# Causal attention layers with layer norm and a top-two expert network

A Trainium2 kernel in raw Bass, and a series of changes to it. Each change is traced through the code, then its result is given.

The kernel carries B sequences through three attention phases; an item is one sequence in one phase, and each step of the pipeline is cut into four slots k = 0 to 3. Every engine has its own slot function, which works on several items at different stages: PE forms scores once in max_bank for the row maxima and once in exp_bank for the exponentials, DVE reduces and normalises, ACT evaluates exp and evacuates PSUM, Pool applies the causal selection. Some PSUM banks are shared: mid_bank holds the transposed maxima and the values, post_bank the output transposes, the projection, the router logits and the ranks. Between the two runs of steps the routed rows pass through DRAM to the expert jobs. Counting semaphores such as max_ps, max_done, mT_sb, v_sb and res order the engines, also where two of them would only meet in one PSUM bank.

## The inputs

The reference program's inputs, by name, type and shape:

~~~text
L0_attn_x: float32 [16, 256, 128]
L0_attn_w_qkv: float32 [128, 384]
L0_attn_w_out: float32 [128, 128]
L0_attn_b_out: float32 [128]
L0_ffn_ln1_w: float32 [2, 128]
L0_ffn_ln1_b: float32 [2, 128]
L0_ffn_ln2_w: float32 [2, 128]
L0_ffn_ln2_b: float32 [2, 128]
L0_ffn_wq: float32 [2, 128, 128]
L0_ffn_wk: float32 [2, 128, 128]
L0_ffn_wv: float32 [2, 128, 128]
L0_ffn_wo: float32 [2, 128, 128]
L0_ffn_bq: float32 [2, 128]
L0_ffn_bk: float32 [2, 128]
L0_ffn_bv: float32 [2, 128]
L0_ffn_bo: float32 [2, 128]
L0_ffn_gate_w: float32 [2, 128, 8]
L0_ffn_gate_b: float32 [2, 8]
L0_ffn_e_w1: float32 [2, 8, 128, 512]
L0_ffn_e_b1: float32 [2, 8, 512]
L0_ffn_e_w2: float32 [2, 8, 512, 128]
L0_ffn_e_b2: float32 [2, 8, 128]
~~~

## The kernel

This version passes the check below. Parts that the changes do not touch are left out, as marked.

~~~python
from contextlib import ExitStack
import numpy as np
import concourse.bass as bass
from concourse import mybir
ALU = mybir.AluOpType
ACT = mybir.ActivationFunctionType
AX = mybir.AxisListType
F32 = mybir.dt.float32
BF16 = mybir.dt.bfloat16
I32 = mybir.dt.int32
U32 = mybir.dt.uint32
P = 128
H = 16
HD = P // H
HG = 4
NG = H // HG
E = 8
TOP = 2
EPS = 1e-5
SCALE = float(HD) ** -0.5
TWO_ONES = float(np.array([0x3F803F80], np.uint32).view(np.float32)[0])
MASKED = -1e30
TERM = [(0, 0), (0, 1), (0, 2), (1, 0), (1, 1), (2, 0)]
TERMS = len(TERM)
ROWS = TERMS * HD
SHIFT = P - 2
SPREAD = 4
NPRE, NRSTD, NRES, NSPLIT = 4, 4, 14, 3
STACK_DMAS = TERMS
NTOP, NPLACE = 6, 7
def need(eng, sem, value):
    if isinstance(value, int) and value <= 0:
        return
    eng.wait_ge(sem, value)
def build(nc, x_in, w_qk, w_v, w_o, b_qk, b_v, b_o, ln1, ln2, gate_w, gate_b, e_w1, e_b1, e_w2, e_b2, out):
    B, T, D = x_in.shape
    assert D == P and T == 2 * P and B % 2 == 0 and B >= 10
    L, _, _, DFF = e_w1.shape
    FC = DFF // P
    NT = B * 2
    MAXJ = B
    JOBS = TOP * B + E
    REG = (MAXJ + 1) * T
    pe, act, dve, pool, sp = nc.tensor, nc.scalar, nc.vector, nc.gpsimd, nc.sync
    with ExitStack() as ctx:
        def sb(name, shape, dt=F32):
            return ctx.enter_context(nc.sbuf_tensor(name, shape, dt))
        def sem(name):
            return ctx.enter_context(nc.semaphore(name))
        bank = [ctx.enter_context(nc.psum_tensor(f"bank{i}", [P, 512], F32)) for i in range(8)]
        max_bank, exp_bank = bank[0:2], bank[2:4]
        pv_bank, pre_bank, mid_bank, post_bank = bank[4:8]
        v_bank, lg_bank = mid_bank[:, T:2 * T], post_bank[:, T:T + 2 * E]
        rank_bank, sum_bank = post_bank[:, T + 4 * E:T + 6 * E], post_bank[:, T + 6 * E:T + 7 * E]
        fold_bank = [pv_bank[:, n * P:(n + 1) * P] for n in range(3)]
        x_all = sb("x_all", [P, NT, P])
        f_all = sb("f_all", [P, NT, P])
        hT_all = sb("hT_all", [P, NT * P])
        wqk_s = sb("wqk_s", [P, 3, 2, P])
        wv_s = sb("wv_s", [P, 3, P])
        wo_s = sb("wo_s", [P, 3, P])
        bqk_s = sb("bqk_s", [P, 3, 2])
        bv_s = sb("bv_s", [P, 3, P])
        bo_s = sb("bo_s", [P, 3, P])
        ln1_s = sb("ln1_s", [P, 3, 2])
        ln2_s = sb("ln2_s", [P, L, 2])
        gw_s = sb("gw_s", [P, L, E])
        gb_s = sb("gb_s", [P, L, E])
        w1_s = sb("w1_s", [P, E, DFF])
        w2_s = sb("w2_s", [P, E, FC, P])
        b1_s = sb("b1_s", [P, L, E, FC])
        ident = sb("ident", [P, P])
        identb = sb("identb", [P, P], BF16)
        maskneg = sb("maskneg", [P, HG, P], BF16)
        ones = sb("ones", [P, P])
        power = sb("power", [P, 2])
        iota_e = sb("iota_e", [P, E])
        pre_st = sb("pre_st", [P, 2, 6])
        pre_mv = sb("pre_mv", [P, 2, 2, 2])
        pre_r = sb("pre_r", [P, 2, 2])
        xn = sb("xn", [P, 2, 2, P])
        xT = sb("xT", [P, 2, T])
        qkf = sb("qkf", [P, 2, T])
        rest = sb("rest", [P, 2, T])
        parts = sb("parts", [P, 2, 2, 3, T], BF16)
        stack = sb("stack", [P, 2, H, 2, T], BF16)
        vaug = sb("vaug", [P, 2, 2, H, 32])
        negm = sb("negm", [P, 2, 2, HG])
        mparts = sb("mparts", [P, 2, 2, 2, HG], BF16)
        mT = sb("mT", [2 * HG, 2, T], BF16)
        prob1 = sb("prob1", [P, 2, HG, P])
# ... lines 92 to 149 left out
        x_routed = nc.dram_tensor("x_routed", [E * REG + T, P], F32, kind="Internal").ap()
        y_routed = nc.dram_tensor("y_routed", [JOBS * T, P], F32, kind="Internal").ap()
        const_ok, waited = sem("const_ok"), sem("waited")
        vconst_ok, qstack_ok, kstack_ok = sem("vconst_ok"), sem("qstack_ok"), sem("kstack_ok")
        x_first, x_rest = sem("x_first"), sem("x_rest")
# ... lines 155 to 181 left out
        SMALL, LATER = 5 * 16, 7 * 16
# ... lines 183 to 185 left out
            def __init__(self, v, par, phase):
                self.v, self.par, self.phase = v, par, phase
                self.b = v - phase * B
        def item(step, d):
            n, par, phase, lo, hi = step
            if isinstance(n, int):
                v = n + d
                return Item(v, v % 2, v // B) if lo <= v < hi else None
            return Item(n + d, (par + d) % 2, phase)
        def step_phase(step):
            n, par, phase, lo, hi = step
            return 2 if lo == 2 * B else 1
        def group(step, k, lag):
            d, g = divmod(k - lag, NG)
            return item(step, d), g
        def run_steps(eng, slot, lo, hi):
            def peeled(a, b):
                for n in range(a, b):
                    for k in range(NG):
                        slot((n, n % 2, None, lo, hi), k)
# ... lines 206 to 215 left out
        def behind(slot, step, then):
            def both(at, k):
                slot(at, k)
                n = (at[0] - step) * NG + k if isinstance(at[0], int) else -1
                if 0 <= n < len(then):
                    then[n]()
            return both
        def alone(eng):
            eng.sem_inc(waited, 1)
        def unit(i, g, u):
            return 12 * i.v + 3 * g + u + 1
        def stack_ready(i):
            return 8 * STACK_DMAS * (i.v + (2 if i.par == 0 else 1))
        def rows_ready(i, g):
            return 32 * i.v + 16 * (g // 2 + 1)
        def pe_max(i, g, u):
            p0 = HG * g
            if g == 0 and u == 0:
                pe.wait_ge(stack_dma[i.par], stack_ready(i))
            need(pe, max_done, unit(i, g, u) - 2)
            bk = max_bank[(g + u) % 2]
            q, k = stack[0:SHIFT, i.par, :, 0], stack[0:SHIFT, i.par, :, 1]
            if u == 0:
                o = bk[:].rearrange("p (h k) -> p h k", h=HG)
                nc.tensor.matmul(o, identb[:], maskneg[:], start=True, stop=False, skip_group_check=True)
                for h in range(HG):
                    m = nc.tensor.matmul(o[:, h], q[:, p0 + h, 0:P], k[:, p0 + h, 0:P],
                                         start=False, stop=True, skip_group_check=True)
            else:
                o = bk[:].rearrange("p (h k) -> p h k", h=2)
                nc.tensor.matmul(o[:, :, P:T], identb[:], maskneg[:, 0:2], start=True, stop=False,
                                 skip_group_check=True)
                for h in range(2):
                    hh = p0 + 2 * (u - 1) + h
                    m = nc.tensor.matmul(o[:, h], q[:, hh, P:T], k[:, hh, :],
                                         start=False, stop=True, skip_group_check=True)
            m.then_inc(max_ps, 1)
        def pe_scores(i, g, u):
            p0 = HG * g
            if u == 0:
                pe.wait_ge(row_dma[g % 2], rows_ready(i, g))
            need(pe, exp_done, unit(i, g, u) - 2)
            bk = exp_bank[(g + u) % 2]
            q, k = stack[:, i.par, :, 0], stack[:, i.par, :, 1]
            if u == 0:
                for h in range(HG):
                    m = nc.tensor.matmul(bk[:, h * P:(h + 1) * P], k[:, p0 + h, P:T], q[:, p0 + h, P:T],
                                         start=True, stop=True)
            else:
                for h in range(2):
                    hh = p0 + 2 * (u - 1) + h
                    m = nc.tensor.matmul(bk[:, h * T:(h + 1) * T], k[:, hh, 0:P], q[:, hh, :],
                                         start=True, stop=True)
            m.then_inc(sT_ps, 1)
        def pe_values(i, g):
            G = 4 * i.v + g
            need(pe, v_sb, i.v + 1)
            pe.wait_ge(sel_done, 2 * G + 2)
            need(pe, ot_sb, G)
            for kb in range(2):
                for h in range(HG):
                    o = pv_bank[32 * h:32 * h + 32, kb * P:T]
                    w = vaug[:, i.par, kb, HG * g + h]
                    m = nc.tensor.matmul(o, w, (prob0, prob1)[kb][:, g % 2, h], start=kb == 0, stop=kb == 1,
                                         skip_group_check=True)
            m.then_inc(pv_ps, 1)
        def pe_max_T(i, g):
            G = 4 * i.v + g
            pe.wait_ge(negmax, 2 * G + 2)
            need(pe, mT_sb, G)
            o = mid_bank[0:2 * HG, 0:P].bitcast(BF16)
            for qb in range(2):
                m = nc.tensor.transpose(o[:, qb * P:(qb + 1) * P],
                                        mparts[:, g % 2, qb].rearrange("p a h -> p (a h)"), identb[:])
            m.then_inc(maxT_ps, 1)
# ... lines 291 to 296 left out
        def pe_qk(i):
            pe.wait_ge(xT_sb, i.v + 1)
            if i.v - 4 >= B if isinstance(i.v, int) else i.phase > 0:
                pe.wait_ge(hT_sb, i.v - 4 - B + 1)
            for t in range(2):
                m = nc.tensor.matmul(pre_bank[:, t * T:(t + 1) * T], wqk_s[:, i.phase, t], xT[:, i.par],
                                     start=True, stop=True)
            m.then_inc(qk_ps, 1)
        def pe_v(i):
            for j in range(2):
                m = nc.tensor.matmul(v_bank[:, j * P:(j + 1) * P], xT[:, i.par, j * P:(j + 1) * P],
                                     wv_s[:, i.phase], start=True, stop=True)
            m.then_inc(v_ps, 1)
        def pe_o1(i, qb):
            if qb == 0:
                pe.wait_ge(ot_sb, 4 * i.v + 4)
                need(pe, res, NRES * (i.v - 1) + 1)
            else:
                pe.wait_ge(attn_n, 4 * i.v + 2)
            for g in range(NG):
                m = nc.tensor.transpose(post_bank[:, g * P:(g + 1) * P], oT[:, i.par, g, qb * P:(qb + 1) * P],
                                        ident[:])
            m.then_inc(o1_ps, 1)
        def pe_o2(i):
            pe.wait_ge(attn_n, 4 * i.v + 4)
            for qb in range(2):
                m = nc.tensor.transpose(post_bank[:, qb * P:(qb + 1) * P], on[:, i.par, qb], ident[:])
            m.then_inc(o2_ps, 1)
        def pe_o3(i):
            pe.wait_ge(onT_sb, i.v + 1)
            for qb in range(2):
                m = nc.tensor.matmul(post_bank[:, qb * P:(qb + 1) * P], onT[:, i.par, qb * P:(qb + 1) * P],
                                     wo_s[:, i.phase], start=True, stop=True)
            m.then_inc(o3_ps, 1)
        def pe_hT(i):
            pe.wait_ge(res, NRES * i.v + NRES)
            end = (2 if i.v < 2 * B else 3) * B if isinstance(i.v, int) else None
            pe.wait_ge(qkf_sb, 4 * (min(i.v + 4, end) if end else i.v + 4))
            for j in range(2):
                m = nc.tensor.transpose(pre_bank[:, T + j * P:T + (j + 1) * P], hn[:, i.par, j], ident[:])
            m.then_inc(hT_ps, 1)
        def pe_logits(i):
            pe.wait_ge(hT_sb, i.v - B + 1)
            need(pe, lg_sb, i.v - B)
            for j in range(2):
                m = nc.tensor.matmul(lg_bank[:, j * E:(j + 1) * E], hT[:, i.par, j * P:(j + 1) * P],
                                     gw_s[:, 0], start=True, stop=True)
            m.then_inc(lg_ps, 1)
        def pe_rank(i):
            u = i.v - B
            pe.wait_ge(placed, NPLACE * u + 2)
            a = either[:].rearrange("p t e -> p (t e)")
            nc.tensor.matmul(rank_bank, before[:], a, start=True, stop=False, skip_group_check=True)
            nc.tensor.matmul(rank_bank[:, E:2 * E], onesb[:], either[:, 0], start=False, stop=True,
                             skip_group_check=True)
            nc.tensor.matmul(sum_bank, onesb[:], either[:, 0], start=True, stop=False, skip_group_check=True)
            nc.tensor.matmul(sum_bank, onesb[:], either[:, 1], start=False, stop=True,
                             skip_group_check=True).then_inc(rank_ps, 1)
        def pe_slot(step, k):
            first = item(step, -4)
            cur, nxt, nxt2, old, older, oldest = (item(step, d) for d in (0, 1, 2, -1, -2, -3))
            (ie, ge), (iv, gv), (im, gm) = group(step, k, 2), group(step, k, 3), group(step, k, 1)
            if cur:
                pe_max(cur, k, 0)
            if ie:
                pe_scores(ie, ge, 0)
            if k == 0 and nxt:
                pe_qk(nxt)
            if k == 3 and old:
                if oldest and oldest.phase == 1:
                    pe.wait_ge(lg_sb, oldest.v - B + 1)
                if first and first.phase == 1:
                    pe.wait_ge(placed, NPLACE * (first.v - B) + 4)
                pe_o1(old, 0)
            if im:
                if gm == 0:
                    pe.wait_ge(v_sb, im.v + 1)
                if gm == 2 and nxt:
                    pe.wait_ge(v_sb, nxt.v + 1)
                pe_max_T(im, gm)
            if cur:
                pe_max(cur, k, 1)
            if ie:
                pe_scores(ie, ge, 1)
            if k == 0 and older:
                pe_o2(older)
            if k == 3 and older and older.phase > 0:
                pe_hT(older)
            if cur:
                pe_max(cur, k, 2)
            if ie:
                pe_scores(ie, ge, 2)
            if iv:
                pe_values(iv, gv)
            if k == 0 and older:
                pe_o3(older)
            if k == 1 and older and oldest and oldest.phase == 1:
                pe.wait_ge(res, NRES * older.v + 1)
            if k == 1 and oldest and oldest.phase == 1:
                pe_logits(oldest)
            if k == 1 and first and first.phase == 1:
                pe_rank(first)
            if k == 2 and nxt:
                if im:
                    pe.wait_ge(mT_sb, 4 * im.v + gm + 1)
                pe_v(nxt)
            if k == 3 and older and older.phase > 0 and nxt2:
                pe.wait_ge(hT_sb, older.v - B + 1)
            if k == 3 and nxt2:
                pe_xT(nxt2)
            if k == 3 and old:
                pe_o1(old, 1)
        def act_exp(i, g, u):
            act.wait_ge(sT_ps, unit(i, g, u))
            if u == 0:
                need(act, pv_ps, 4 * i.v + g - 1)
            bk = exp_bank[(g + u) % 2]
            if u == 0:
                o, s = prob1[:, g % 2].rearrange("p h q -> p (h q)"), bk[:]
            else:
                o, s = prob0[:, g % 2, 2 * u - 2:2 * u].rearrange("p h q -> p (h q)"), bk[:]
            nc.scalar.activation(o, s, ACT.Exp, scale=SCALE).then_inc(exp_done, 1)
        def act_oT(i, g):
            act.wait_ge(pv_ps, 4 * i.v + g + 1)
            if g == 0:
                need(act, o1_ps, 2 * (i.v - 2) + 2)
            nc.scalar.copy(oT[:, i.par, g], pv_bank[:, 0:T]).then_inc(ot_sb, 1)
        def act_mT(i, g):
            act.wait_ge(maxT_ps, 4 * i.v + g + 1)
            need(act, row_dma[g % 2], rows_ready(i, g) - 16)
            nc.scalar.copy(mT[:, g % 2], mid_bank[0:2 * HG, 0:P].bitcast(BF16)).then_inc(mT_sb, 1)
        def act_qk(i, t):
            if t == 0:
# ... lines 430 to 432 left out
            for o in (qkf[:, t], parts[:, i.par, t, 0]):
                nc.scalar.activation(o, pre_bank[:, t * T:(t + 1) * T], ACT.Identity,
                                     bias=bqk_s[:, i.phase, t:t + 1]).then_inc(qkf_sb, 1)
        def act_values(i):
            act.wait_ge(v_ps, i.v + 1)
            need(act, pv_ps, 4 * (i.v - 2) + 4)
            if isinstance(i.v, int) and i.v == 0:
                act.wait_ge(kstack_ok, 2)
            nc.scalar.copy(vaug[:, i.par].rearrange("p j h c -> p (j h) c")[:, :, 0:HD],
                           v_bank.rearrange("p (s d) -> p s d", d=HD)).then_inc(v_sb, 1)
        def pe_fold_T():
            pe.wait_ge(later_ld, LATER)
            for n in range(3):
                m = nc.tensor.transpose(fold_bank[n], bv_s[:, n], ident[:])
            m.then_inc(fold_ps, 1)
        def act_fold():
            act.wait_ge(fold_ps, 1)
            for n in range(3):
                nc.scalar.copy(bvT[:, n], fold_bank[n]).then_inc(fold_sb, 1)
        def pe_fold():
            pe.wait_ge(fold_sb, 3)
            for n in range(3):
                m = nc.tensor.matmul(fold_bank[n], bvT[:, n], wo_s[:, n], start=True, stop=True)
            m.then_inc(fold_ps, 1)
        def dve_fold():
            dve.wait_ge(fold_ps, 2)
            for n in range(3):
                nc.vector.tensor_tensor(bo_s[:, n], fold_bank[n], bo_s[:, n], ALU.add).then_inc(bo_ok, 1)
        def act_part(i):
            act.wait_ge(split, NSPLIT * i.v + 1)
            nc.scalar.copy(parts[:, i.par, :, 1], rest[:]).then_inc(split, 1)
        def act_slot(step, k):
            cur, nxt, nxt2, old, older = (item(step, d) for d in (0, 1, 2, -1, -2))
            (ie, ge), (io, go), (im, gm) = group(step, k, 2), group(step, k, 4), group(step, k, 1)
            if k == 3 and nxt:
                act_values(nxt)
            if io:
                act_oT(io, go)
            if ie:
                act_exp(ie, ge, 0)
            if im:
                act_mT(im, gm)
            if k == 0 and nxt:
                act_qk(nxt, 0)
            if ie:
                act_exp(ie, ge, 1)
            if k == 1 and nxt:
                act_part(nxt)
            if k == 0 and older:
                act.wait_ge(o2_ps, older.v + 1)
                need(act, o3_ps, older.v - 1)
                nc.scalar.copy(onT[:, older.par], post_bank[:, 0:T]).then_inc(onT_sb, 1)
            if k == 3 and older and older.phase > 0:
                act.wait_ge(hT_ps, older.v - B + 1)
                if older.phase == 1:
                    need(act, lg_ps, older.v - B - 1)
                    rows = hT[:, older.par]
                else:
                    rows = hT_all[:, bass.ds(older.b * T, T)]
                nc.scalar.activation(rows, pre_bank[:, T:2 * T], ACT.Identity,
                                     scale=ln2_s[:, older.phase - 1, 0:1], bias=ln2_s[:, older.phase - 1, 1:2])\
                  .then_inc(hT_sb, 1)
            if ie:
                act_exp(ie, ge, 2)
            if k == 0 and nxt:
                act_qk(nxt, 1)
            if k == 3 and nxt2:
                act.wait_ge(xT_ps, nxt2.v + 1)
                need(act, v_ps, nxt2.v - 1)
                nc.scalar.activation(xT[:, nxt2.par], pre_bank[:, 0:T], ACT.Identity,
                                     scale=ln1_s[:, nxt2.phase, 0:1], bias=ln1_s[:, nxt2.phase, 1:2])\
                  .then_inc(xT_sb, 1)
        def dve_reduce(i, g, u):
            dve.wait_ge(max_ps, unit(i, g, u))
            if u == 0:
                need(dve, negmax, 2 * (4 * i.v + g) - 2)
            bk = max_bank[(g + u) % 2]
            if u == 0:
                o, s = negm[:, g % 2, 0], bk[:].rearrange("p (h k) -> p h k", h=HG)
            else:
                o, s = negm[:, g % 2, 1, 2 * u - 2:2 * u], bk[:].rearrange("p (h k) -> p h k", h=2)
            nc.vector.tensor_reduce(o, s, AX.X, ALU.max, negate=True).then_inc(max_done, 1)
        def dve_split_max(i, g):
            G = 4 * i.v + g
            dve.wait_ge(max_done, unit(i, g, 2))
            need(dve, maxT_ps, G - 1)
            nc.vector.tensor_copy(mparts[:, g % 2, :, 0], negm[:, g % 2]).then_inc(negmax, 1)
            dve.wait_ge(negmax, 2 * G + 1)
            nc.vector.tensor_tensor(mparts[:, g % 2, :, 1], negm[:, g % 2], mparts[:, g % 2, :, 0],
                                    ALU.subtract).then_inc(negmax, 1)
        def dve_norm(i, qb):
            dve.wait_ge(o1_ps, 2 * i.v + qb + 1)
            o = post_bank[:].rearrange("p (h c) -> p h c", c=32)
            need(dve, o2_ps, i.v - 1)
            nc.vector.reciprocal(rden[:, qb], o[:, :, HD]).then_inc(attn_n, 1)
            dve.wait_ge(attn_n, 4 * i.v + 2 * qb + 1)
            nc.vector.tensor_tensor(on[:, i.par, qb].rearrange("p (h d) -> p h d", d=HD), o[:, :, 0:HD],
                                    rden[:, qb].unsqueeze(2).to_broadcast([P, H, HD]),
                                    ALU.mult).then_inc(attn_n, 1)
        def dve_stats(src, st, s, base):
            need(dve, s, base)
            alone(dve)
            for j in range(2):
                nc.vector.bn_stats(st[:, j], src[j]).then_inc(s, 1)
        def dve_moments(st, mv, s, base):
            dve.wait_ge(s, base + 2)
            alone(dve)
            for j in range(2):
                nc.vector.bn_aggr(mv[:, j], st[:, j]).then_inc(s, 1)
        def tiles(t, i):
            return [t[:, bass.ds(2 * i.b + j, 1), :].rearrange("p a d -> p (a d)") for j in range(2)]
        def pair(t, i):
            return t[:, bass.ds(2 * i.b, 2), :]
        def dve_normal(dst, src, mv, r, s, last=1):
            for j in range(2):
                nc.vector.tensor_scalar(dst[j], src[j], mv[:, j, 0:1], r[:, j:j + 1],
                                        ALU.subtract, ALU.mult).then_inc(s, last if j else 1)
        def dve_residual(i):
# ... lines 551 to 555 left out
            if i.phase > 0:
                dve.wait_ge(res, base + 1)
                nc.vector.tensor_tensor(pair(f_all, i), pair(f_all, i), att[:, i.par], ALU.add).then_inc(res, 1)
        def summed(i):
            return NRES * i.v + (2 if i.phase > 0 else 1)
        def dve_residual_stats(i):
            src = tiles(f_all, i) if i.phase > 0 else [att[:, i.par, j] for j in range(2)]
            dve_stats(src, post_st, res, summed(i))
        def dve_residual_moments(i):
            need(dve, post_rstd, NRSTD * (i.v - 2) + 2)
            dve_moments(post_st, post_mv[:, i.par], res, summed(i))
# ... lines 567 to 571 left out
                    need(dve, hk_sb, i.v - B - 1)
                dve_normal([hn[:, i.par, j] for j in range(2)], tiles(f_all, i), post_mv[:, i.par],
                           post_r[:, i.par], res, NRES - 7)
            else:
                att_j = [att[:, i.par, j] for j in range(2)]
                dve_normal(att_j, att_j, post_mv[:, i.par], post_r[:, i.par], res)
        def dve_x(i):
            dve.wait_ge(res, NRES * i.v + 7)
            nc.vector.tensor_tensor(pair(x_all, i), pair(x_all, i), att[:, i.par], ALU.add).then_inc(res, 1)
        def dve_f(i):
            dve.wait_ge(post_rstd, NRSTD * i.v + NRSTD)
            dve_normal(tiles(f_all, i), tiles(x_all, i), mv2[:, i.par], r2[:, i.par], res)
        def dve_logits(i):
            dve.wait_ge(lg_ps, i.v - B + 1)
            need(dve, top, NTOP * (i.v - B))
            nc.vector.tensor_tensor(lgt[:], lg_bank.rearrange("p (j e) -> p j e", j=2),
                                    gb_s[:, 0:1].to_broadcast([P, 2, E]), ALU.add).then_inc(lg_sb, 1)
        def dve_top(i, piece):
            u = i.v - B
            at = NTOP * u
            if piece == 0:
                dve.wait_ge(lg_sb, u + 1)
                need(dve, top, at)
                alone(dve)
                for j in range(2):
                    nc.vector.max(out=mx[:, j], in_=lgt[:, j]).then_inc(top, 1)
            elif piece == 1:
                dve.wait_ge(top, at + 2)
                alone(dve)
                for j in range(2):
# ... lines 602 to 604 left out
            else:
                dve.wait_ge(top, at + 4)
                alone(dve)
                nc.vector.tensor_copy(expert_all[:, bass.ds(2 * i.b, 2)], mi[:, :, 0:TOP]).then_inc(top, 1)
        def dve_place(i, piece):
# ... lines 610 to 622 left out
            elif piece == 1:
                dve.wait_ge(placed, at + 1)
                need(dve, rank_ps, u)
                nc.vector.tensor_tensor(either[:], onehot[:, :, 0], onehot[:, :, 1], ALU.add).then_inc(placed, 1)
            elif piece == 2:
                dve.wait_ge(rank_ps, u + 1)
                nc.vector.tensor_tensor(places[:], rank_bank.rearrange("p (t e) -> p t e", t=2),
                                        counts[:].unsqueeze(1).to_broadcast([P, 2, E]), ALU.add)\
                  .then_inc(placed, 1)
                dve.wait_ge(placed, at + 3)
                nc.vector.tensor_tensor(counts[:], sum_bank, counts[:], ALU.add).then_inc(placed, 1)
            elif piece == 3:
                dve.wait_ge(placed, at + 4)
                for t in range(2):
                    m = nc.vector.tensor_tensor(picked[:, t], onehot[:, t],
                                                places[:, t:t + 1].to_broadcast([P, TOP, E]), ALU.mult)
                m.then_inc(placed, 1)
            elif piece == 4:
                dve.wait_ge(placed, at + 5)
                nc.vector.tensor_reduce(place, picked[:], AX.X, ALU.add).then_inc(placed, 1)
            else:
                dve.wait_ge(placed, at + 6)
                need(dve, x_sent[i.par], sent(i) - 16 * 2 * TOP)
                nc.vector.scalar_tensor_tensor(out=x_at[:, i.par], in0=expert, scalar=float(REG), in1=place,
                                               op0=ALU.mult, op1=ALU.add).then_inc(placed, 1)
        def sent(i):
            return 8 * 2 * TOP * (i.v - B + (2 if i.par == 0 else 1))
# ... lines 650 to 659 left out
        def fetched(i):
            return 8 * 2 * TOP * (i.v - 2 * B + (2 if i.par == 0 else 1))
        def dve_mean(i):
            dve.wait_ge(hT_sb, i.v - B + 1)
            nc.vector.tensor_reduce(hmean[:, bass.ds(i.b, 1)], hT_all[:, bass.ds(i.b * T, T)], AX.X,
                                    ALU.add).then_inc(lg_sb, 1)
        def dve_input(i):
            if i.phase == 0:
                dve.wait_ge(*((x_first, 16) if isinstance(i.v, int) and i.v < 4 else (x_rest, 16)))
            elif i.phase == 1:
                dve.wait_ge(res, NRES * (i.v - B) + NRES)
            else:
                dve.wait_ge(combined, 4 * (i.v - 2 * B) + 4)
            return tiles(x_all if i.phase == 0 else f_all, i)
        def dve_slot(step, k):
            cur, nxt, nxt2, old, older, oldest, first = (item(step, d) for d in (0, 1, 2, -1, -2, -3, -4))
            ranked, placing = oldest and oldest.phase == 1, first and first.phase == 1
            if cur:
                dve_reduce(cur, k, 0)
            if k == 0 and older:
                dve_norm(older, 1)
            if k == 0 and oldest and oldest.phase == 2:
                dve_mean(oldest)
            if k == 1 and older:
                dve_residual(older)
            if k == 2 and nxt2:
                dve_stats(dve_input(nxt2), pre_st, pre_stats, NPRE * nxt2.v)
            if k == 2 and older:
                dve_residual_moments(older)
# ... lines 689 to 737 left out
            if k == 3 and older and older.phase == 0:
                need(dve, post_rstd, NRSTD * (older.v - 2) + 4)
                dve_moments(st2, mv2[:, older.par], res, NRES * older.v + 8)
        def pool_rstd(mv, r, s, base, last=1):
            alone(pool)
            nc.gpsimd.tensor_scalar(r, mv[:, :, 1], EPS, None, ALU.add).then_inc(s, 1)
            pool.wait_ge(s, base + 1)
            nc.gpsimd.tensor_tensor(r, r, power[:], ALU.pow).then_inc(s, last)
        def pool_select(i, g, u):
            pool.wait_ge(exp_done, unit(i, g, 2 * u))
            alone(pool)
            t = prob1[:, g % 2] if u == 0 else prob0[:, g % 2, :, 0:P]
            nc.gpsimd.affine_select(out=t, in_=t, compare_op=ALU.is_ge, fill=0.0, base=0,
                                    pattern=[[0, HG], [1, P]], channel_multiplier=-1).then_inc(sel_done, 1)
        def pool_rest(i):
            base = NSPLIT * i.v
            pool.wait_ge(qkf_sb, 4 * i.v + 4)
            need(pool, split, base)
            alone(pool)
            nc.gpsimd.tensor_tensor(rest[:], qkf[:], parts[:, i.par, :, 0], ALU.subtract).then_inc(split, 1)
        def pool_part(i):
            pool.wait_ge(split, NSPLIT * i.v + 2)
            alone(pool)
            nc.gpsimd.tensor_tensor(parts[:, i.par, :, 2], rest[:], parts[:, i.par, :, 1],
                                    ALU.subtract).then_inc(split, 1)
# ... lines 763 to 771 left out
        def pool_fetch(i, n):
            u = i.v - 2 * B
            t, rank = divmod(n, TOP)
            if n == 0:
# ... lines 776 to 781 left out
                alone(pool)
                nc.gpsimd.tensor_copy(y_at[:, i.par], y_at_all[:, bass.ds(2 * i.b, 2)]).then_inc(fetch_at, 1)
                pool.wait_ge(fetch_at, u + 1)
                alone(pool)
# ... lines 786 to 789 left out
        def pool_slot(step, k):
# ... lines 791 to 798 left out
            if k == 0 and oldest and oldest.phase == 0:
                pool.wait_ge(res, NRES * oldest.v + 12)
                pool_rstd(mv2[:, oldest.par], r2[:, oldest.par], post_rstd, NRSTD * oldest.v + 2)
            if ie:
# ... lines 803 to 817 left out
            if k == 3 and oldest and oldest.phase == 1:
                pool.wait_ge(res, NRES * oldest.v + NRES)
                need(pool, x_sent[oldest.par], sent(oldest) - 16 * 2 * TOP)
                alone(pool)
                nc.gpsimd.tensor_copy(hk[:, oldest.par], hn[:, oldest.par]).then_inc(hk_sb, 1)
        def term_rows(t):
            first = t % SPREAD + (t // SPREAD) * SPREAD * HD
            return slice(first, first + SPREAD * (HD - 1) + 1, SPREAD)
# ... lines 826 to 835 left out
        def sp_slot(step, k):
# ... lines 837 to 840 left out
            if im:
                sp.wait_ge(mT_sb, 4 * im.v + gm + 1)
                alone(sp)
                need(sp, sT_ps, 12 * (im.v - 2) + 3 * gm + 3)
                alone(sp)
                sp.dma_start(stack[SHIFT:P, im.par, HG * gm:HG * (gm + 1), 0],
                             mT[:, gm % 2, :]).then_inc(row_dma[gm % 2], 16)
            if k == 2 and nxt:
                sp_stack(nxt, range(2, 6))
# ... lines 850 to 852 left out
        RUNS = [(0, 2 * B), (2 * B, 3 * B)]
        CHOSEN, G0 = 12, 15
        NTABLE_JOBS, NTABLE = 18, 26
        def dve_tables():
            n = [0]
            def step(ins):
                n[0] += 1
                ins.then_inc(table, 1)
                dve.wait_ge(table, n[0])
            def view(shape):
                size = int(np.prod(shape[1:]))
                names = "abc"[:len(shape) - 1]
                spec = "p (" + " ".join(names) + ") -> p " + " ".join(names)
                return tb[:, 0:size].rearrange(spec, **dict(zip(names[1:], shape[2:])))
# ... lines 867 to 910 left out
        def act_gap():
            act.wait_ge(top, NTOP * B)
            nc.scalar.activation(gap_all[:], gap_all[:], ACT.Exp).then_inc(gate_a, 1)
        def dve_gate():
            n = [0]
            N = B
# ... lines 917 to 925 left out
            def step(ins):
                n[0] += 1
                ins.then_inc(gate_v, 1)
                dve.wait_ge(gate_v, n[0])
            def wide(i):
                return gsm[:, i, 0:N].unsqueeze(2).to_broadcast([P, N, E])
# ... lines 932 to 953 left out
        def act_gate():
            act.wait_ge(gate_v, CHOSEN - 1)
            N = B
            nc.scalar.activation(gsm[:, 5, 0:N], gsm[:, 4, 0:N], ACT.Exp).then_inc(gate_a, 1)
        def pe_gate():
            pe.wait_ge(gate_p, 1)
            nc.tensor.matmul(pre_bank[:, 0:B * E], ones[:], gtmp[:, 0, 0:B].rearrange("p b e -> p (b e)"),
                             start=True, stop=True).then_inc(gate_p, 1)
        def pe_hidden(j, par, rows):
            pe.wait_ge(w1_got, j + 1)
# ... lines 964 to 987 left out
        def pool_w1(j, par, table_entry):
            e = nc.gpsimd.value_load(table_entry, min_val=0, max_val=E - 1)
            need(pool, h_ps, 2 * j - 2)
            alone(pool)
            nc.gpsimd.tensor_copy(w1_job[:, par:par + 1], w1_s[:, bass.ds(e, 1)]).then_inc(w1_got, 1)
        def dve_w2(layer, j, par, e):
            need(dve, y_ps, j - 1)
# ... lines 995 to 999 left out
        def dve_b1(layer, j, par, e):
            need(dve, gelu_done, FC * (j - 1))
            alone(dve)
            nc.vector.tensor_copy(b1_job[:, par:par + 1], b1_s[:, layer, bass.ds(e, 1)]).then_inc(b1_got, 1)
        def expert_of(table_entry):
            return nc.vector.value_load(table_entry, min_val=0, max_val=E - 1)
# ... lines 1006 to 1013 left out
        def ahead(j, d):
            return not isinstance(j, int) or j + d < JOBS
        def times(j, par):
            return 8 * (j + (2 if par == 0 else 1))
# ... lines 1018 to 1024 left out
            def hidden(j, par):
                pe.wait_ge(xjT_sb, j + 1)
                pe_hidden(j, par, xjT[:, par])
# ... lines 1028 to 1038 left out
        def act_jobs():
            def rows_T(j, par):
                act.wait_ge(xjT_ps, j + 1)
                need(act, h_ps, 2 * j - 2)
                nc.scalar.activation(xjT[:, par], bank[6 + par][:, 0:T], ACT.Identity,
                                     scale=ln2_s[:, 0, 0:1], bias=ln2_s[:, 0, 1:2]).then_inc(xjT_sb, 1)
            def body(j, par):
                if ahead(j, 2):
# ... lines 1047 to 1053 left out
        def entry(table, j):
            return table[0:1, j:j + 1] if isinstance(j, int) else table[0:1, bass.ds(j, 1)]
        def pool_jobs():
            def body(j, par):
                if ahead(j, 2):
                    pool_w1(j + 2, par, entry(job_e, j + 2))
# ... lines 1060 to 1082 left out
        def pads(eng, experts):
            for e in experts:
                row = eng.value_load(pad_row[0:1, e:e + 1], min_val=0, max_val=E * REG - T)
                eng.dma_start(x_routed[bass.ds(row, T)].rearrange("(t p) d -> p t d", p=P), zeros[:])\
                   .then_inc(pad_dma, 16)
        def sp_jobs():
# ... lines 1089 to 1094 left out
            def body(j, par):
# ... lines 1096 to 1099 left out
                at = bass.ds(j * T, T)
                sp.dma_start(y_routed[at].rearrange("(t p) d -> p t d", p=P), yj[:, par]).then_inc(y_sent[par], 16)
            sp.wait_ge(table, NTABLE_JOBS)
            pads(sp, range(0, E // 2))
# ... lines 1104 to 1111 left out
            def rows(b):
                return hT_all[:, bass.ds(b * T, T)]
# ... lines 1114 to 1149 left out
        def dve_final_scale(u):
            need(dve, fin_n, 2 * u)
            dve.wait_ge(fin_q, 2 * u + 2)
            nc.vector.scalar_tensor_tensor(out=r2[:, 1], in0=mv2[:, 0, :, 0], scalar=-1.0, in1=r2[:, 0],
                                           op0=ALU.mult, op1=ALU.mult).then_inc(fin_p, 1)
        def pool_final(u):
            pool.wait_ge(fin_v, 4 * u + 4)
            need(pool, fin_n, 2 * u)
            pool_rstd(mv2[:, 0], r2[:, 0], fin_q, 2 * u)
# ... lines 1159 to 1166 left out
        def dve_final_x(u):
            dve.wait_ge(fin_n, 2 * u + 2)
            x = x_all[:, bass.ds(2 * u, 2), :]
            nc.vector.tensor_tensor(x, x, hn[:, 0], ALU.add).then_inc(fin_x, 1)
# ... lines 1171 to 1238 left out
            def filled():
                sp.wait_ge(qstack_ok, 1)
                sp.wait_ge(kstack_ok, 3)
# ... lines 1242 to 1250 left out
        def _(_):
            nc.gpsimd.memset(ident[:], 0.0).then_inc(const_ok, 1)
            nc.gpsimd.memset(maskneg[:], 0.0).then_inc(const_ok, 1)
            nc.gpsimd.memset(power[:], -0.5).then_inc(const_ok, 1)
            nc.gpsimd.memset(before[:], 1.0).then_inc(const_ok, 1)
            nc.gpsimd.memset(earlier[:], 1.0).then_inc(const_ok, 1)
            nc.gpsimd.iota(iota_j[:], pattern=[[1, JOBS]], base=0, channel_multiplier=0,
                           allow_small_or_imprecise_dtypes=True).then_inc(const_ok, 1)
            nc.gpsimd.iota(iota_e[:], pattern=[[1, E]], base=0, channel_multiplier=0,
                           allow_small_or_imprecise_dtypes=True).then_inc(const_ok, 1)
            pool.wait_ge(const_ok, 7)
            nc.gpsimd.affine_select(out=before[:], in_=before[:], compare_op=ALU.is_gt, fill=0.0, base=0,
                                    pattern=[[1, P]], channel_multiplier=-1).then_inc(const_ok, 1)
            nc.gpsimd.affine_select(out=earlier[:], in_=earlier[:], compare_op=ALU.is_gt, fill=0.0, base=0,
                                    pattern=[[1, E], [-1, E]], channel_multiplier=0).then_inc(const_ok, 1)
            nc.gpsimd.affine_select(out=ident[:], in_=ident[:], compare_op=ALU.not_equal, fill=1.0, base=0,
                                    pattern=[[-1, P]], channel_multiplier=1).then_inc(const_ok, 1)
            nc.gpsimd.affine_select(out=maskneg[:], in_=maskneg[:], compare_op=ALU.is_ge, fill=MASKED, base=0,
                                    pattern=[[0, HG], [-1, P]], channel_multiplier=1).then_inc(const_ok, 1)
            pool.wait_ge(const_ok, 11)
            nc.gpsimd.tensor_copy(identb[:], ident[:]).then_inc(const_ok, 1)
            def fill():
                nc.gpsimd.memset(stack[:, :, :, 0].bitcast(F32), 0.0).then_inc(qstack_ok, 1)
            run_steps(pool, behind(pool_slot, -1, [fill]), *RUNS[0])
            pool_jobs()
            run_steps(pool, pool_slot, *RUNS[1])
            pool_experts()
        @block.scalar
        def _(_):
            act.dma_start(bqk_s[:], b_qk).then_inc(small_ld, 16)
            act.dma_start(bv_s[:], b_v.partition_broadcast(P)).then_inc(small_ld, 16)
            for t, d in ((bo_s, b_o), (gb_s, gate_b), (b2_all, e_b2[:, 0])):
                act.dma_start(t[:], d.partition_broadcast(P)).then_inc(later_ld, 16)
# ... lines 1284 to 1296 left out
            def loaded():
                act.wait_ge(later_ld, LATER)
                act_fold()
                first()
# ... lines 1301 to 1312 left out
        def _(_):
            def fill():
                nc.vector.memset(vaug[:], 0.0).then_inc(kstack_ok, 1)
                dve.wait_ge(kstack_ok, 1)
                nc.vector.memset(vaug[:, :, :, :, HD:HD + 1], 1.0).then_inc(kstack_ok, 1)
                nc.vector.memset(stack[:, :, :, 1].bitcast(F32), TWO_ONES).then_inc(kstack_ok, 1)
            nc.vector.memset(ones[:], 1.0).then_inc(vconst_ok, 1)
# ... lines 1320 to 1322 left out
            dve.wait_ge(small_ld, SMALL)
            dve.wait_ge(const_ok, 12)
            def loaded():
                fill()
                dve.wait_ge(later_ld, LATER)
            def nothing():
                pass
            def folded():
                dve.wait_ge(bo_ok, 3)
# ... lines 1332 to 1338 left out
        def _(_):
            pe.wait_ge(const_ok, 12)
            pe.wait_ge(vconst_ok, 4)
            pe.wait_ge(small_ld, SMALL)
# ... lines 1343 to 1347 left out
def kernel(**inputs):
# ... lines 1349 to 1354 left out
    def by_feature(w):
        return w.reshape(-1, H, HD).transpose(0, 2, 1).reshape(w.shape)
    def rows(vectors):
        return np.stack(vectors)
    def columns(vectors):
        return np.stack(vectors, axis=-1)
# ... lines 1361 to 1384 left out
    args = [nc.dram_tensor(k, v.shape, mybir.dt.from_np(v.dtype), kind="ExternalInput").ap()
            for k, v in arrays.items()]
    out = nc.dram_tensor("out", x.shape, F32, kind="ExternalOutput").ap()
# ... lines 1388 to 1391 left out
~~~

## The check

Each version is built for the chip and then run in the instruction-level simulator with its race detector on. The run must end, and the outputs must be finite and agree with the reference within bounds. A version can fail by a data race (a PSUM bank conflict among them), a semaphore race, a deadlock, NaN or inf, wrong values, a read of memory that it has not written, or a refusal by the build. The simulator fills memory that was never written with NaN and refuses most reads of bytes that still belong to an earlier tile.

## Change 1, to the kernel above

~~~diff
--- before.py
+++ after.py
@@ -71,7 +71,8 @@
         b1_s = sb("b1_s", [P, L, E, FC])
         ident = sb("ident", [P, P])
         identb = sb("identb", [P, P], BF16)
-        maskneg = sb("maskneg", [P, HG, P], BF16)
+        maskneg = sb("maskneg", [P, 2, P], BF16)
+        masked = sb("masked", [P, 3, 2 * T], BF16)
         ones = sb("ones", [P, P])
         power = sb("power", [P, 2])
         iota_e = sb("iota_e", [P, E])
@@ -237,18 +238,13 @@
             q, k = stack[0:SHIFT, i.par, :, 0], stack[0:SHIFT, i.par, :, 1]
             if u == 0:
                 o = bk[:].rearrange("p (h k) -> p h k", h=HG)
-                nc.tensor.matmul(o, identb[:], maskneg[:], start=True, stop=False, skip_group_check=True)
                 for h in range(HG):
-                    m = nc.tensor.matmul(o[:, h], q[:, p0 + h, 0:P], k[:, p0 + h, 0:P],
-                                         start=False, stop=True, skip_group_check=True)
+                    m = nc.tensor.matmul(o[:, h], q[:, p0 + h, 0:P], k[:, p0 + h, 0:P], start=True, stop=True)
             else:
                 o = bk[:].rearrange("p (h k) -> p h k", h=2)
-                nc.tensor.matmul(o[:, :, P:T], identb[:], maskneg[:, 0:2], start=True, stop=False,
-                                 skip_group_check=True)
                 for h in range(2):
                     hh = p0 + 2 * (u - 1) + h
-                    m = nc.tensor.matmul(o[:, h], q[:, hh, P:T], k[:, hh, :],
-                                         start=False, stop=True, skip_group_check=True)
+                    m = nc.tensor.matmul(o[:, h], q[:, hh, P:T], k[:, hh, :], start=True, stop=True)
             m.then_inc(max_ps, 1)
         def pe_scores(i, g, u):
             p0 = HG * g
@@ -507,11 +503,16 @@
             if u == 0:
                 need(dve, negmax, 2 * (4 * i.v + g) - 2)
             bk = max_bank[(g + u) % 2]
-            if u == 0:
-                o, s = negm[:, g % 2, 0], bk[:].rearrange("p (h k) -> p h k", h=HG)
-            else:
-                o, s = negm[:, g % 2, 1, 2 * u - 2:2 * u], bk[:].rearrange("p (h k) -> p h k", h=2)
-            nc.vector.tensor_reduce(o, s, AX.X, ALU.max, negate=True).then_inc(max_done, 1)
+            alone(dve)
+            heads, size = (HG, P) if u == 0 else (2, T)
+            mask = maskneg[:].rearrange("p j k -> p (j k)")[:, T - size:T]
+            for h in range(heads):
+                at = h if u == 0 else 2 * u - 2 + h
+                m = nc.vector.tensor_tensor_reduce(
+                    out=masked[:, u, h * size:(h + 1) * size], in0=bk[:, h * size:(h + 1) * size], in1=mask, scale=-1.0,
+                    scalar=-MASKED, op0=ALU.add, op1=ALU.min,
+                    accum_out=negm[:, g % 2, 0 if u == 0 else 1, at:at + 1])
+            m.then_inc(max_done, 1)
         def dve_split_max(i, g):
             G = 4 * i.v + g
             dve.wait_ge(max_done, unit(i, g, 2))
@@ -581,6 +582,14 @@
         def dve_f(i):
             dve.wait_ge(post_rstd, NRSTD * i.v + NRSTD)
             dve_normal(tiles(f_all, i), tiles(x_all, i), mv2[:, i.par], r2[:, i.par], res)
+        def dve_values(i):
+            dve.wait_ge(v_ps, i.v + 1)
+            need(dve, pv_ps, 4 * (i.v - 2) + 4)
+            for j in range(2):
+                m = nc.vector.tensor_tensor(vaug[:, i.par, j, :, 0:HD],
+                                            v_bank[:, j * P:(j + 1) * P].rearrange("p (h d) -> p h d", h=H),
+                                            bv_s[:, i.phase].rearrange("p (h d) -> p h d", h=H), ALU.add)
+            m.then_inc(v_sb, 1)
         def dve_logits(i):
             dve.wait_ge(lg_ps, i.v - B + 1)
             need(dve, top, NTOP * (i.v - B))
@@ -673,6 +682,7 @@
             return tiles(x_all if i.phase == 0 else f_all, i)
         def dve_slot(step, k):
             cur, nxt, nxt2, old, older, oldest, first = (item(step, d) for d in (0, 1, 2, -1, -2, -3, -4))
+            im, gm = group(step, k, 1)
             ranked, placing = oldest and oldest.phase == 1, first and first.phase == 1
             if cur:
                 dve_reduce(cur, k, 0)
@@ -1265,8 +1275,8 @@
                                     pattern=[[1, E], [-1, E]], channel_multiplier=0).then_inc(const_ok, 1)
             nc.gpsimd.affine_select(out=ident[:], in_=ident[:], compare_op=ALU.not_equal, fill=1.0, base=0,
                                     pattern=[[-1, P]], channel_multiplier=1).then_inc(const_ok, 1)
-            nc.gpsimd.affine_select(out=maskneg[:], in_=maskneg[:], compare_op=ALU.is_ge, fill=MASKED, base=0,
-                                    pattern=[[0, HG], [-1, P]], channel_multiplier=1).then_inc(const_ok, 1)
+            nc.gpsimd.affine_select(out=maskneg[:, 1], in_=maskneg[:, 1], compare_op=ALU.is_ge, fill=MASKED, base=0,
+                                    pattern=[[-1, P]], channel_multiplier=1).then_inc(const_ok, 1)
             pool.wait_ge(const_ok, 11)
             nc.gpsimd.tensor_copy(identb[:], ident[:]).then_inc(const_ok, 1)
             def fill():
~~~

The change drops the identb/maskneg matmuls from pe_max, lets dve_reduce add the mask and take the negated maximum per head with tensor_tensor_reduce, and adds a masked scratch and an uncalled dve_values. Two things are to be checked: whether every write to masked[:, u] is ordered after the earlier write of the same bytes, and whether the scale, mask and scalar values leave the negated causal maximum in negm.

`unit(i, g, u)` is `12 * i.v + 3 * g + u + 1`, max_done rises once per unit on the last head, and masked[:, u] comes round every third unit. Inside a unit the heads fill 4 x 128 or 2 x 256 columns, disjoint slices of `2 * T` = 512. Unit N starts behind `dve.wait_ge(max_ps, unit(i, g, u))`, and pe_max raises that count after `need(pe, max_done, unit(i, g, u) - 2)`. Unit N - 2 is then complete, and the earlier write of the same bytes belongs to unit N - 3, ahead of it in VectorE's strict FIFO. The writes are ordered.

Each head takes score plus mask, multiplies by `scale=-1.0` and keeps the minimum, starting from `-MASKED` = 1e30. maskneg[:, 0] stays zero and maskneg[:, 1] holds MASKED where the key lies past the query. `[:, T - size:T]` picks block 1 for u == 0 and both blocks for the 256 keys of u = 1 and 2. A masked key gives about 1e30, the diagonal key a plain negated score. The F32 negm receives minus the causal maximum.

Verdict: it passes the check.

Result: the version passed the check.

## Change 2, on top of change 1

~~~diff
--- before.py
+++ after.py
@@ -72,7 +72,7 @@
         ident = sb("ident", [P, P])
         identb = sb("identb", [P, P], BF16)
         maskneg = sb("maskneg", [P, 2, P], BF16)
-        masked = sb("masked", [P, 3, 2 * T], BF16)
+        masked = sb("masked", [P, T], BF16)
         ones = sb("ones", [P, P])
         power = sb("power", [P, 2])
         iota_e = sb("iota_e", [P, E])
@@ -509,7 +509,7 @@
             for h in range(heads):
                 at = h if u == 0 else 2 * u - 2 + h
                 m = nc.vector.tensor_tensor_reduce(
-                    out=masked[:, u, h * size:(h + 1) * size], in0=bk[:, h * size:(h + 1) * size], in1=mask, scale=-1.0,
+                    out=masked[:, 0:size], in0=bk[:, h * size:(h + 1) * size], in1=mask, scale=-1.0,
                     scalar=-MASKED, op0=ALU.add, op1=ALU.min,
                     accum_out=negm[:, g % 2, 0 if u == 0 else 1, at:at + 1])
             m.then_inc(max_done, 1)
@@ -582,14 +582,6 @@
         def dve_f(i):
             dve.wait_ge(post_rstd, NRSTD * i.v + NRSTD)
             dve_normal(tiles(f_all, i), tiles(x_all, i), mv2[:, i.par], r2[:, i.par], res)
-        def dve_values(i):
-            dve.wait_ge(v_ps, i.v + 1)
-            need(dve, pv_ps, 4 * (i.v - 2) + 4)
-            for j in range(2):
-                m = nc.vector.tensor_tensor(vaug[:, i.par, j, :, 0:HD],
-                                            v_bank[:, j * P:(j + 1) * P].rearrange("p (h d) -> p h d", h=H),
-                                            bv_s[:, i.phase].rearrange("p (h d) -> p h d", h=H), ALU.add)
-            m.then_inc(v_sb, 1)
         def dve_logits(i):
             dve.wait_ge(lg_ps, i.v - B + 1)
             need(dve, top, NTOP * (i.v - B))
@@ -682,7 +674,6 @@
             return tiles(x_all if i.phase == 0 else f_all, i)
         def dve_slot(step, k):
             cur, nxt, nxt2, old, older, oldest, first = (item(step, d) for d in (0, 1, 2, -1, -2, -3, -4))
-            im, gm = group(step, k, 1)
             ranked, placing = oldest and oldest.phase == 1, first and first.phase == 1
             if cur:
                 dve_reduce(cur, k, 0)
~~~

The change shrinks masked to one [P, T] scratch that every tensor_tensor_reduce in dve_reduce writes from column 0, and deletes the uncalled dve_values and the unused im, gm. Two things are to be checked: whether successive writes to masked[:, 0:size] need no semaphore between them, and whether the single max_done increment on the last head covers all the accum_out writes to negm.

For u == 0 the loop issues four tensor_tensor_reduce instructions back to back, each with `out=masked[:, 0:size]` and size = 128. The waits and `alone(dve)` stand in front of the loop, and `m.then_inc(max_done, 1)` stands behind it. Head 0 raises nothing and head 1 waits for nothing, yet both write columns 0 to 127. The Trainium skill's VectorE page calls the flush between two instructions a start-to-start gap and no fence for data. The kernel itself separates two overlapping DVE writes in fill(), where `dve.wait_ge(kstack_ok, 1)` stands between the memsets of vaug. Here head 1's write to masked is unordered against head 0's, already in the first unit.

The accum_out targets are negm columns `at:at + 1`, 0 to 3 for u == 0, so no two heads share one. The heads pass through one strict FIFO, and the last head's increment fires on its completion, so negm is covered.

No printed line reads masked, so on a chip the order of these writes would alter no result. The race detector's rule is what the first two heads break.

Verdict: it fails with a data race.

Result: the version failed with a data race.

~~~text
RaceCondition: Single-core race (core 0)
WRITE(masked) without proper synchronization with prior op WRITE(masked) which is DVE instruction #20, but this WRITE is only synchronized with DVE instructions through #19.
Prior Instruction I-6463 : DVE TENSOR_TENSOR_REDUCE_ADD_MIN out=[dt.bfloat16@masked_set:[[256, 128], [1, 128]], dt.float32@negm_set:[[16, 128], [1, 1]]] in=[dt.float32@bank0_set:[[512, 128], [1, 128]], dt.bfloat16@maskneg_set+128:[[256, 128], [1, 128]], 1000000000000000000000000000000, -1] isa_opcode=174 verify=True op_name=TENSOR_TENSOR_REDUCE_ADD_MIN rd1_en=True subdim=0 shape=CustomDveShape.TTSS imm2=0.0 row=1 perf_max=0 stateful=False 
[cut]
~~~

## Change 3, on top of change 1

~~~diff
--- before.py
+++ after.py
@@ -503,7 +503,6 @@
             if u == 0:
                 need(dve, negmax, 2 * (4 * i.v + g) - 2)
             bk = max_bank[(g + u) % 2]
-            alone(dve)
             heads, size = (HG, P) if u == 0 else (2, T)
             mask = maskneg[:].rearrange("p j k -> p (j k)")[:, T - size:T]
             for h in range(heads):
@@ -582,14 +581,6 @@
         def dve_f(i):
             dve.wait_ge(post_rstd, NRSTD * i.v + NRSTD)
             dve_normal(tiles(f_all, i), tiles(x_all, i), mv2[:, i.par], r2[:, i.par], res)
-        def dve_values(i):
-            dve.wait_ge(v_ps, i.v + 1)
-            need(dve, pv_ps, 4 * (i.v - 2) + 4)
-            for j in range(2):
-                m = nc.vector.tensor_tensor(vaug[:, i.par, j, :, 0:HD],
-                                            v_bank[:, j * P:(j + 1) * P].rearrange("p (h d) -> p h d", h=H),
-                                            bv_s[:, i.phase].rearrange("p (h d) -> p h d", h=H), ALU.add)
-            m.then_inc(v_sb, 1)
         def dve_logits(i):
             dve.wait_ge(lg_ps, i.v - B + 1)
             need(dve, top, NTOP * (i.v - B))
@@ -682,7 +673,6 @@
             return tiles(x_all if i.phase == 0 else f_all, i)
         def dve_slot(step, k):
             cur, nxt, nxt2, old, older, oldest, first = (item(step, d) for d in (0, 1, 2, -1, -2, -3, -4))
-            im, gm = group(step, k, 1)
             ranked, placing = oldest and oldest.phase == 1, first and first.phase == 1
             if cur:
                 dve_reduce(cur, k, 0)
~~~

The change removes alone(dve) between the waits and the tensor_tensor_reduce loop in dve_reduce, and deletes the uncalled dve_values and the unused im, gm. Two things are to be checked: whether the first tensor_tensor_reduce can itself carry the wait left directly before it, and whether the writes to masked[:, u] stay ordered from one group to the next.

`alone(dve)` is only `eng.sem_inc(waited, 1)`; the counts of max_ps, negmax and max_done are untouched by its removal. What now stands directly before the loop is `need(dve, negmax, ...)`, itself behind the max_ps wait, for u == 0 and `dve.wait_ge(max_ps, ...)` for the other units. The Trainium skill's page on advanced engine details lists semaphore readiness among the things an engine instruction itself waits for. The first tensor_tensor_reduce is therefore held by the wait, and the remaining heads stand behind it in a strict FIFO. No head reads bk before pe_max has finished it.

masked[:, 0] of item 0 is written by unit 1 and again by unit 4, group 1. Unit 4 needs max_ps >= 4, and pe_max raised that after `need(pe, max_done, 2)`. Units 1 and 2 have completed by then. The distance is three units for every u and the chain reaches back two, so each rewrite is ordered. For negm, `2 * (4 * i.v + g) - 2` counts both increments of dve_split_max for the group two back, the last reader of negm[:, g % 2].

Verdict: it passes the check.

Result: the version passed the check.

## Change 4, to the kernel above

~~~diff
--- before.py
+++ after.py
@@ -390,7 +390,7 @@
                 pe_values(iv, gv)
             if k == 0 and older:
                 pe_o3(older)
-            if k == 1 and older and oldest and oldest.phase == 1:
+            if k == 1 and older and (nxt or oldest and oldest.phase == 1):
                 pe.wait_ge(res, NRES * older.v + 1)
             if k == 1 and oldest and oldest.phase == 1:
                 pe_logits(oldest)
~~~

The change makes pe_slot wait at k == 1 for the first res increment of older whenever nxt exists, where before it waited only with a phase-1 oldest. Two things are to be checked: whether dve_residual(older) can reach that res increment without needing anything PE issues after the wait, and whether the count NRES * older.v + 1 is right in every phase and at the edges of RUNS.

In a step with nxt, the wait at k == 1 stands behind `pe_max(cur, k, 2)`, which has `need(pe, max_done, unit(i, g, u) - 2)`, that is unit(cur, 1, 0). There PE gets to the wait only when dve_reduce(cur, 1, 0) has completed. In dve_slot the next call at k == 1 is `dve_residual(older)`, so DVE is already there. It consumes the projection from pe_o3(older), issued in PE's slot k == 0 after pe_o2(older). In the newly included steps PE's next work is slot k == 2: attention of cur, the last values of old, and pe_v(nxt). None of it feeds older's projection, so no circle can close.

pe_o1(old, 0) at k == 3 of the same step awaits `NRES * (i.v - 1) + 1` with i = old, and old.v - 1 is older.v. The new line asks for that same number two slots earlier, in every phase. v runs on from 2 * B in the second entry of RUNS without a reset. In a run's first steps item() gives None for older, and both the wait and dve_residual are skipped. Without nxt the former condition remains.

Verdict: it passes the check.

Result: the version passed the check.

## Change 5, to the kernel above

~~~diff
--- before.py
+++ after.py
@@ -396,7 +396,7 @@
                 pe_logits(oldest)
             if k == 1 and first and first.phase == 1:
                 pe_rank(first)
-            if k == 2 and nxt:
+            if k == 1 and nxt:
                 if im:
                     pe.wait_ge(mT_sb, 4 * im.v + gm + 1)
                 pe_v(nxt)
~~~

The change issues pe_v(nxt) in slot k == 1 of pe_slot, not k == 2, so its mT_sb wait now names the group transposed in that slot. Two things are to be checked: whether v_bank has been read by act_values for the previous item before pe_v rewrites it, and whether pe_max_T and act_values keep apart in mid_bank while the values wait there until k == 3.

In slot k == 1, group(step, k, 1) gives im = cur and gm = 0. Before pe_max_T(cur, 0) PE executes `pe.wait_ge(v_sb, im.v + 1)`, a count that act_values(cur) raises when its read of v_bank has completed. pe_v(nxt) comes later in the same slot, so the previous values have been read before the rewrite. Its own wait, mT_sb >= 4 * cur.v + 1, also puts act_mT(cur, 0)'s read of the bank behind it. ACT reaches that act_mT with scores and values PE issued earlier.

The values then lie in mid_bank through slot k == 2, where pe_max_T(cur, 1) writes columns 0:P and leaves T:2 * T alone. act_mT(cur, 1) awaits maxT_ps for that write in ACT's slot k == 2, ahead of act_values(nxt) at the head of slot k == 3, so the write is over before the values are read. PE's next write to the bank is pe_max_T(cur, 2) in slot k == 3. There gm == 2, and `pe.wait_ge(v_sb, nxt.v + 1)` holds it until act_values(nxt) has completed. The two stay apart.

Verdict: it passes the check.

Result: the version passed the check.

## Change 6, to the kernel above

~~~diff
--- before.py
+++ after.py
@@ -396,7 +396,7 @@
                 pe_logits(oldest)
             if k == 1 and first and first.phase == 1:
                 pe_rank(first)
-            if k == 2 and nxt:
+            if k == 1 and nxt:
                 if im:
                     pe.wait_ge(mT_sb, 4 * im.v + gm + 1)
                 pe_v(nxt)
@@ -464,7 +464,7 @@
         def act_slot(step, k):
             cur, nxt, nxt2, old, older = (item(step, d) for d in (0, 1, 2, -1, -2))
             (ie, ge), (io, go), (im, gm) = group(step, k, 2), group(step, k, 4), group(step, k, 1)
-            if k == 3 and nxt:
+            if k == 2 and nxt:
                 act_values(nxt)
             if io:
                 act_oT(io, go)
~~~

The change issues pe_v(nxt) at k == 1 and act_values(nxt) at the head of slot k == 2 in act_slot, each one slot earlier. Two things are to be checked: whether the pv_ps count that act_values awaits can be reached before act_oT and act_exp of that slot have run, and whether act_values and pe_max_T stay out of mid_bank at the same time.

act_values(nxt), now at the head of ACT's slot k == 2, awaits pv_ps `4 * (i.v - 2) + 4`. pe_values(old, 3) raises that count in PE's slot k == 2 after `need(pe, ot_sb, G)`, G = 4 * old.v + 3. act_oT(old, 2) supplies that ot_sb, but it stands behind act_values on the ACT queue. From nxt.v = 2 on, ACT awaits pv_ps and PE awaits ot_sb in a closed circle. For nxt.v = 1 the count is 0, need() drops the wait, and step 0 goes through.

In step 0, act_values(nxt) reads v_bank of item 1 with only v_ps >= 2 in front. PE's slot k == 2 writes mid_bank[0:8, 0:P] by pe_max_T for item 0, group 1. Its waits are negmax and `need(pe, mT_sb, G)` with G = 1, which act_mT raised in ACT's slot k == 1, before act_values. In front of pe_max_T, v_sb is awaited only for gm == 0 and gm == 2, and gm is 1 here.

PE's write and ACT's read share one bank and partitions 0 to 7 with nothing between them. This collision in step 0 comes before the circle of step 1.

Verdict: it fails with a data race.

Result: the version failed with a data race.

~~~text
PsumBankConflict: PSUM bank conflict (core 0): PE WRITE(bank6) and the earlier Activation READ(bank6) both use PSUM bank 6, partitions 0-31, and nothing orders them: the earlier instruction is Activation instruction #29 and engine PE is only synchronized with Activation instructions through #26. Two engines may not access one 2048-byte PSUM bank within the same 32-partition quadrant at the same time, reads included and whether or not their bytes overlap (here partitions 0-127 on Activation and 0-7 on PE): the bank is one single-ported RAM per partition and the hardware does not arbitrate. On trn2 the NEFF runs to completion and NRT reports TRAINIUM_NC_ERROR_TYPE_PSUM_COLLISION (NRT_EXEC_COMPLETED_WITH_ERR, code 1004), a colliding read can return corrupted data and a colliding Activation or DVE write is mostly dropped; measured for every pairing of a PE write, an Activation read or write and a DVE read or write in one block, clean across quadrants and across banks. Order the two with a semaphore wait, or put them on different banks. (neuron-cc's scheduler fences such pairs, in a pass concourse does not run; Tile serializes the accesses to each PSUM bank.)
[cut]
~~~

## Change 7, to the kernel above

~~~diff
--- before.py
+++ after.py
@@ -464,8 +464,6 @@
         def act_slot(step, k):
             cur, nxt, nxt2, old, older = (item(step, d) for d in (0, 1, 2, -1, -2))
             (ie, ge), (io, go), (im, gm) = group(step, k, 2), group(step, k, 4), group(step, k, 1)
-            if k == 3 and nxt:
-                act_values(nxt)
             if io:
                 act_oT(io, go)
             if ie:
@@ -478,6 +476,8 @@
                 act_exp(ie, ge, 1)
             if k == 1 and nxt:
                 act_part(nxt)
+            if k == 2 and nxt:
+                act_values(nxt)
             if k == 0 and older:
                 act.wait_ge(o2_ps, older.v + 1)
                 need(act, o3_ps, older.v - 1)
~~~

The change moves act_values(nxt) in act_slot from the head of slot k == 3 to slot k == 2, after act_exp(ie, ge, 1) and act_part's place, leaving PE as it was. Two things are to be checked: whether PE can reach pe_values and pe_v of slot k == 2 without any later ACT instruction, and whether vaug[:, i.par] has had its last reader before act_values writes it.

ACT's slot k == 2 is now act_oT(old, 2), act_exp(cur, 0, 0), act_mT(cur, 1), act_exp(cur, 0, 1), act_values(nxt), act_exp(cur, 0, 2). PE's waits in that slot name earlier entries: pe_scores(cur, 0, 2) needs exp_done at unit(cur, 0, 0), pe_values(old, 3) needs ot_sb 4 * old.v + 3 from act_oT(old, 2), and pe_v needs mT_sb 4 * cur.v + 2 from act_mT(cur, 1). pe_max_T(cur, 1) has gm = 1 and awaits no v_sb. So pv_ps and v_ps rise without anything behind act_values. PE next writes mid_bank in pe_max_T(cur, 2), behind `pe.wait_ge(v_sb, nxt.v + 1)`.

vaug[:, i.par] was last filled for item i.v - 2, which is old. Its four readers are pe_values(old, 0) to pe_values(old, 3), and `need(act, pv_ps, 4 * (i.v - 2) + 4)` counts all four. For items 0 and 1 that count is not positive, since there is no earlier reader; `act.wait_ge(kstack_ok, 2)` at item 0 puts both memsets of vaug first. The write is ordered.

Verdict: it passes the check.

Result: the version passed the check.

## Change 8, on top of change 3

~~~diff
--- before.py
+++ after.py
@@ -72,7 +72,7 @@
         ident = sb("ident", [P, P])
         identb = sb("identb", [P, P], BF16)
         maskneg = sb("maskneg", [P, 2, P], BF16)
-        masked = sb("masked", [P, 3, 2 * T], BF16)
+        masked = sb("masked", [P, T], BF16)
         ones = sb("ones", [P, P])
         power = sb("power", [P, 2])
         iota_e = sb("iota_e", [P, E])
@@ -508,7 +508,7 @@
             for h in range(heads):
                 at = h if u == 0 else 2 * u - 2 + h
                 m = nc.vector.tensor_tensor_reduce(
-                    out=masked[:, u, h * size:(h + 1) * size], in0=bk[:, h * size:(h + 1) * size], in1=mask, scale=-1.0,
+                    out=masked[:, 0:size], in0=bk[:, h * size:(h + 1) * size], in1=mask, scale=-1.0,
                     scalar=-MASKED, op0=ALU.add, op1=ALU.min,
                     accum_out=negm[:, g % 2, 0 if u == 0 else 1, at:at + 1])
             m.then_inc(max_done, 1)
~~~

The change shrinks masked to a [P, T] scratch and makes every tensor_tensor_reduce in dve_reduce write its elementwise result from column 0. Two things are to be checked: whether consecutive writes to masked[:, 0:size], by the heads of a unit and by successive units, are safe without a wait between them, and whether size never exceeds the width of masked.

In dve_reduce the max_ps wait, and for u == 0 the negmax wait, come once before the loop, and the only increment is `m.then_inc(max_done, 1)` after it. For u == 0 the loop has four heads, and each now writes `masked[:, 0:size]`, columns 0 to 127. Between head 0 and head 1 no semaphore is raised and none is awaited. Standing in one FIFO is issue order; consecutive VectorE instructions are not fenced against each other, and fill() puts `dve.wait_ge(kstack_ok, 1)` between its two overlapping memsets. Head 1's write of masked is unordered against head 0's.

Successive units of the first group fail too: unit N + 1 awaits max_ps, behind which pe_max saw max_done only through N - 1, so unit N's writes are not covered. The heads of the first unit are met first, since two of them are issued before any second unit.

size is P = 128 or T = 256, and masked has T = 256 columns, so the width is enough. No printed line reads masked, so a chip's results would not change; the detector's rule against unordered writes is broken.

Verdict: it fails with a data race.

Result: the version failed with a data race.

~~~text
RaceCondition: Single-core race (core 0)
WRITE(masked) without proper synchronization with prior op WRITE(masked) which is DVE instruction #20, but this WRITE is only synchronized with DVE instructions through #19.
Prior Instruction I-6462 : DVE TENSOR_TENSOR_REDUCE_ADD_MIN wait:S[max_ps]>=1 out=[dt.bfloat16@masked_set:[[256, 128], [1, 128]], dt.float32@negm_set:[[16, 128], [1, 1]]] in=[dt.float32@bank0_set:[[512, 128], [1, 128]], dt.bfloat16@maskneg_set+128:[[256, 128], [1, 128]], 1000000000000000000000000000000, -1] isa_opcode=174 verify=True op_name=TENSOR_TENSOR_REDUCE_ADD_MIN rd1_en=True subdim=0 shape=CustomDveShape.TTSS imm2=0.0 row=1 perf_max=0 stateful=False 
[cut]
~~~
